# A change to a kernel

A Trainium2 kernel in raw Bass. Each change is traced through the code before it is run; then its result is given, and at the end why.

## The inputs

From the reference program:

~~~python
kernel_name = 'mk_adj_ffn_d2_adj_r2_b73b27'
~~~

The reference program's inputs, by name, type and shape:

~~~text
x: float32 [512, 128]
adj: int32 [512, 512]
L0_gnn_h_neigh: float32 [512, 128]
L0_gnn_Wq: float32 [128, 128]
L0_gnn_bq: float32 [128]
L0_gnn_Wk: float32 [128, 128]
L0_gnn_bk: float32 [128]
L0_gnn_Wv: float32 [128, 128]
L0_gnn_bv: float32 [128]
L0_gnn_Wo: float32 [128, 128]
L0_gnn_bo: float32 [128]
L0_gnn_E: float32 [2, 128]
L0_ffn_W1: float32 [128, 512]
L0_ffn_b1: float32 [512]
L0_ffn_Wg: float32 [512, 8]
L0_ffn_bg: float32 [8]
L0_ffn_Wd: float32 [8, 512, 128]
L0_ffn_bd: float32 [8, 128]
L1_gnn_Wq: float32 [128, 128]
L1_gnn_Wk: float32 [128, 128]
L1_ffn_Wg: float32 [128, 8]
L1_ffn_bg: float32 [8]
L1_ffn_W1: float32 [8, 128, 512]
L1_ffn_b1: float32 [8, 512]
L1_ffn_W2: float32 [8, 512, 128]
L1_ffn_b2: float32 [8, 128]
~~~

## The kernel

This version passes the check below. Parts that the changes do not touch are left out, as marked.

~~~python
from contextlib import ExitStack
import concourse.bass as bass
from concourse import mybir
F32 = mybir.dt.float32
F32R = mybir.dt.float32r
BF16 = mybir.dt.bfloat16
I32 = mybir.dt.int32
U32 = mybir.dt.uint32
ALU = mybir.AluOpType
ACT = mybir.ActivationFunctionType
AX = mybir.AxisListType.X
P = 128
N = 512
T = N // P
D = 128
H = 8
# ... lines 17 to 19 left out
HID = 512
KT = HID // P
E = 8
EH = E // 2
LN_EPS = 1e-5
COS_EPS = 1e-4
# ... lines 26 to 28 left out
BLOCK = 32
# ... lines 30 to 43 left out
N_ROWS = _place(ROWS, [("bv", 2 * P), ("bo", D), ("bg0", E), ("bg1", E), ("iota", E)])
N_CHUNKS = 2 * KT + 2 * E
# ... lines 46 to 52 stand in the diff
PROJ = {"k0": 2, "k1": 3, "q0": 5, "k": 6, "q": 7}
PROJ_NO = {name: i for i, name in enumerate(PROJ)}
V_BANKS = [2, 3]
MT_BANKS = [4, 5, 7, 3]
# ... lines 57 to 63 stand in the diff
        def sem(name):
            return ctx.enter_context(nc.semaphore(name))
        ps = ctx.enter_context(nc.psum_tensor("ps", [P, 8, 512], F32))
        x_sb = sb("x_sb", [P, T, D])
# ... lines 68 to 74 stand in the diff
        w_lo = sb("w_lo", [P, SLOTS, 512], F32R)
        mask = sb("mask", [P, T, N], BF16)
        maskT = sb("maskT", [P, T, N], BF16)
        identb = sb("identb", [P, P], BF16)
        sel = sb("sel", [P, E, P], F32R)
# ... lines 80 to 83 left out
        big = sb("big", [P, 16, 512])
        h_hi = sb("h_hi", [P, KT, 512], F32R)
        h_lo = sb("h_lo", [P, KT, 512], F32R)
        xbo = sb("xbo", [P, T, D])
        x1 = sb("x1", [P, T, D])
        x2 = sb("x2", [P, T, D])
        x3 = sb("x3", [P, T, D])
        xf = sb("xf", [P, T, D])
        f_sb = sb("f_sb", [P, T, D + 2])
        xn = sb("xn", [P, T, D])
        xT = sb("xT", [P, N])
        xT_hi = sb("xT_hi", [P, N], F32R)
        xT_lo = sb("xT_lo", [P, N], F32R)
        attn = sb("attn", [P, T, D])
# ... lines 98 to 103 stand in the diff
        base = sb("base", [P, N_POWERS])
        root = sb("root", [P, N_POWERS])
# ... lines 106 to 109 left out
        rec = sb("rec", [P, 2 * H])
        logit = sb("logit", [P, T, E])
        top = sb("top", [P, T, E])
        topi = sb("topi", [P, T, E], U32)
        topf = sb("topf", [P, T, E])
# ... lines 115 to 121 stand in the diff
        ss = sb("ss", [P, T, 2])
# ... lines 123 to 130 stand in the diff
        proj_hi = h_hi[:, 0:2, :]
# ... lines 132 to 138 stand in the diff
            a, b = EARLY[name]
            w = (b - a) // n
            return early_sb[:, a + i * w:a + (i + 1) * w]
        def l_(name, i=0, n=1):
            a, b = LATE[name]
            w = (b - a) // n
            return late_sb[:, a + i * w:a + (i + 1) * w]
        def early_cols(first, last):
            return slice(EARLY[first][0], EARLY[last][1])
        def r_(name):
            return rows_sb[:, ROWS[name][0]:ROWS[name][1]]
        def tok(t):
            return slice(t * P, (t + 1) * P)
        ident = e_("ident")
        names = """ld_x ld_base ld_all ld_keys ld_wv ld_late ld_rows ld_bias st_out
            mask_made msg_made identb_made sel_made ln1 ln2 ln4 fr
# ... lines 155 to 170 stand in the diff
            old = c - SLOTS
            if old < 0:
                return
            if old < WD_CHUNKS:
                eng.wait_ge(S["gm2"], 2 * T)
            elif (old - WD_CHUNKS) % 2 == 0:
                eng.wait_ge(S["h_mm"], KT * ((old - WD_CHUNKS) // 2 + 1))
            else:
                eng.wait_ge(S["y_mm"], (old - WD_CHUNKS) // 2 + 1)
        @block.sync
        def _(sp):
            sp.dma_start(x_sb[:, :, :], x.rearrange("(t p) d -> p t d", p=P)).then_inc(S["ld_x"], 16)
            c = early_cols("e1", "wk0")
            sp.dma_start(early_sb[:, c], early[:, c]).then_inc(S["ld_keys"], 16)
            c = early_cols("ident", "wq0")
            sp.dma_start(early_sb[:, c], early[:, c]).then_inc(S["ld_base"], 16)
            c = early_cols("wk", "fb1")
            sp.dma_start(early_sb[:, c], early[:, c]).then_inc(S["ld_all"], 16)
# ... lines 189 to 191 left out
            sp.dma_start(early_sb[:, c], early[:, c]).then_inc(S["ld_wv"], 16)
            for t in range(1, T):
                sp.dma_start(adj_sb[:, t, :], adj_t[t]).then_inc(ld_adj[t], 16)
            def stack(dst, src, p):
                sp.dma_start(dst.bitcast(F32), src.bitcast(F32)).then_inc(stacked[p], 16)
            for p in range(1, PAIRS):
                for part_, blocks in ((proj_hi, (0, 2)), (proj_lo, (1,))):
                    sp.wait_ge(S["pr_hi" if part_ is proj_hi else "pr_lo"], PROJ_NO["k"] + 1)
                    sp.wait_ge(S["zeroed_k"], 1)
# ... lines 201 to 206 left out
                sp.wait_ge(S["pr_hi"], PROJ_NO["q"] + 1)
                for b in range(2):
                    stack(q_st[b * BLOCK:(b + 1) * BLOCK, p, :], proj_hi[src, 1, :], p)
# ... lines 210 to 216 stand in the diff
                    sp.wait_ge(S["split"], c - STAGES + 1)
                sp.dma_start(stage[:, c % STAGES, :], chunks[c]).then_inc(ld_stage[c % STAGES], 16)
        @block.gpsimd
        def _(pool):
            nc.gpsimd.memset(minus_half[:, :], -0.5)
            nc.gpsimd.memset(one_row[:, :], 1.0)
            nc.gpsimd.memset(k_st[0:3 * BLOCK, 2:H, :].bitcast(F32), 0.0).then_inc(S["zeroed_k"], 1)
# ... lines 224 to 227 left out
            nc.gpsimd.memset(wT_st[:, :].bitcast(F32), 0.0).then_inc(S["zeroed"], 1)
            def power(name):
                a, b = POWER[name]
                pool.wait_ge(S["power_in"], POWER_NO[name] + 1)
                nc.gpsimd.tensor_tensor(root[:, a:b], base[:, a:b], minus_half[:, 0:b - a], ALU.pow)\
                    .then_inc(S["power_out"], 1)
            def split(c):
                pool.wait_ge(ld_stage[c % STAGES], 16 * (c // STAGES + 1))
                chunk_free(pool, c)
                raw, hi, lo = stage[:, c % STAGES, :], w_hi[:, c % SLOTS, :], w_lo[:, c % SLOTS, :]
# ... lines 238 to 247 stand in the diff
            def add_part(e):
# ... lines 249 to 254 stand in the diff
                if c == 0:
                    pool.wait_ge(S["ld_late"], 16)
                    wg = l_("wg0").rearrange("p (k e) -> p k e", k=KT)
                    nc.gpsimd.tensor_scalar(wg_st[:, :, 0:E], wg, 1.0, 0.0, ALU.mult, ALU.add)\
                        .then_inc(S["wg_hi"], 1)
# ... lines 260 to 283 stand in the diff
                split(c)
            for e in range(2, E - 1):
                add_part(e)
        @block.scalar
        def _(act):
            act.dma_start(rows_sb[:, :], rows.partition_broadcast(P)).then_inc(S["ld_rows"], 16)
            act.wait_ge(S["zeroed"], 1)
            nc.scalar.activation(warm[:, :], minus_half[:, 0:1], ACT.Exp).then_inc(S["warmed"], 1)
            def key_ones(heads):
                b = slice(3 * BLOCK, 4 * BLOCK)
                col = slice(3 * BLOCK + heads.start, 3 * BLOCK + heads.stop)
                nc.scalar.copy(k_st[b, heads, :], ident[b, col].unsqueeze(2)
                               .to_broadcast([BLOCK, heads.stop - heads.start, N])).then_inc(S["ones_made"], 1)
# ... lines 297 to 315 left out
            for h in range(H):
# ... lines 317 to 326 left out
                if h == 4:
                    nc.scalar.copy(o_sb[:, :], ps[:, 7, :]).then_inc(S["o_copied"], 1)
            act.wait_ge(S["warmed"], 1)
            nc.scalar.activation(warm[:, :], warm[:, :], ACT.Gelu).then_inc(S["warmed"], 1)
            act.wait_ge(S["pv1"], 4)
            act.wait_ge(S["o_tr"], 1)
            for i in range(2):
                nc.scalar.copy(o_sb[:, half_cols(i)], ps[:, 7, half_cols(i)]).then_inc(S["o_copied"], 1)
            for i in range(2):
                act.wait_ge(S["at_tr"], i + 1)
                nc.scalar.copy(xT[:, half_cols(i)], ps[:, 2 + i, 0:2 * P]).then_inc(S["at_copied"], 1)
            for i in range(2):
                act.wait_ge(S["xT2_tr"], i + 1)
                nc.scalar.copy(xT[:, half_cols(i)], ps[:, i, 0:2 * P]).then_inc(S["xT2"], 1)
            for c in range(KT):
                act.wait_ge(S["h0_mm"], c + 1)
                nc.scalar.activation(hf[:, c, :], ps[:, 3 + c, :], ACT.Gelu,
                                     bias=e_("hb1", c, KT)).then_inc(S["h0_act"], 1)
            act.wait_ge(S["lg0_mm"], 1)
# ... lines 346 to 376 stand in the diff
                    act.wait_ge(S["h_mm"], i + 1)
                    if i >= KT:
                        act.wait_ge(S["h_lo_s"], i - KT + 1)
                    nc.scalar.activation(hf[:, c, :], ps[:, (c + 1) % 4, :], ACT.Gelu,
                                         bias=e_("fb1", i, E * KT)).then_inc(S["h_act"], 1)
            def broadcast_copy(e):
# ... lines 383 to 388 stand in the diff
            hidden(2)
            broadcast_copy(0)
# ... lines 391 to 395 left out
            for t in range(T):
                act.wait_ge(S["out_made"], t + 1)
                act.dma_start(out[tok(t), :], x3[:, t, :]).then_inc(S["st_out"], 16)
            act.wait_ge(S["st_out"], 16 * T)
        @block.vector
        def _(dve):
            steps = {"n": 0, "stats": 0}
            def then(ins):
                steps["n"] += 1
                ins.then_inc(S["chain_v"], 1)
                dve.wait_ge(S["chain_v"], steps["n"])
            def power(name):
                dve.wait_ge(S["power_out"], POWER_NO[name] + 1)
                return root[:, POWER[name][0]:POWER[name][1]]
            def statistics(src, tiles):
                for t in tiles:
                    last = nc.vector.bn_stats(out=stats[:, t, :], in_=src[:, t, :])
                last.then_inc(S["stat_made"], len(tiles))
                steps["stats"] += len(tiles)
            def variances(tiles, name):
                dve.wait_ge(S["stat_made"], steps["stats"])
                for t in tiles:
                    last = nc.vector.bn_aggr(out=mv[:, t, :], in_=stats[:, t, :])
                then(last)
                a, b = POWER[name]
                nc.vector.tensor_scalar(base[:, a:b], mv[:, tiles[0]:tiles[-1] + 1, 1], LN_EPS, None, ALU.add)\
                    .then_inc(S["power_in"], 1)
            def scaled(src, dst, tiles, name, done):
                rstd = power(name)
# ... lines 425 to 431 stand in the diff
            dve.wait_ge(S["ld_x"], 16)
            statistics(x_sb, range(T))
            variances(range(T), "ln1")
            dve.wait_ge(S["ld_keys"], 16)
            nc.vector.tensor_scalar(msgT[:, :], e_("hnT"), e_("e1"), None, ALU.add).then_inc(S["msg_made"], 1)
# ... lines 437 to 447 left out
            def row_max(p, i):
# ... lines 449 to 451 left out
                nc.vector.tensor_tensor_reduce(out=ps[:, n % 2, :], in0=ps[:, n % 2, :], in1=mask[:, t, :],
                                               scale=1.0, scalar=-3e38, op0=ALU.add, op1=ALU.max,
# ... lines 454 to 503 left out
            nc.vector.tensor_tensor(xbo[:, :, :], x_sb[:, :, :], r_("bo").unsqueeze(1).to_broadcast([P, T, D]),
                                    ALU.add)
# ... lines 506 to 511 stand in the diff
            for half in range(2):
                normalise(1, half, half)
            for i in range(2):
                dve.wait_ge(S["op_mm"], i + 1)
                nc.vector.tensor_tensor(x1[:, 2 * i:2 * i + 2, :], ps[:, 4 + i, 0:2 * P].rearrange(
                    "p (t d) -> p t d", t=2), xbo[:, 2 * i:2 * i + 2, :], ALU.add).then_inc(S["x1_made"], 1)
# ... lines 518 to 522 left out
            nc.vector.tensor_copy(den[:, 0:1], rec[:, 0:1]).then_inc(S["lone_made"], 1)
            for c in range(KT):
                dve.wait_ge(S["h0_act"], c + 1)
                nc.vector.tensor_copy(h_hi[:, c, :], hf[:, c, :]).then_inc(S["h0_hi"], 1)
                dve.wait_ge(S["h0_hi"], c + 1)
                nc.vector.tensor_tensor(h_lo[:, c, :], hf[:, c, :], h_hi[:, c, :], ALU.subtract)\
                    .then_inc(S["h0_lo"], 1)
            def logits_top(x_, bias, x_lo=None):
                then(nc.vector.tensor_tensor(logit[:, :, :], x_, bias.unsqueeze(1).to_broadcast([P, T, E]), ALU.add))
                if x_lo is not None:
                    then(nc.vector.tensor_tensor(logit[:, :, :], logit[:, :, :], x_lo, ALU.add))
                for t in range(T):
                    last = nc.vector.max(out=top[:, t, :], in_=logit[:, t, :])
                then(last)
# ... lines 537 to 541 left out
            dve.wait_ge(S["lg0_tr"], 1)
            lg = ps[:, 6, 0:2 * T * E].rearrange("p (t e) -> p t e", t=T)
            logits_top(lg[:, :, 0:E], r_("bg0"), lg[:, :, E:2 * E])
            nc.vector.tensor_tensor(prob[:, :, :], logit[:, :, :], top[:, :, 0:1].to_broadcast([P, T, E]),
                                    ALU.subtract).then_inc(S["lg0_shift"], 1)
# ... lines 547 to 549 left out
            then(nc.vector.reciprocal(prec[:, :], psum_[:, :]))
            for t in range(T):
                last = nc.vector.tensor_scalar(gate[:, t, 0:E], r_("iota"), topf[:, t, 0:1], prec[:, t:t + 1],
# ... lines 553 to 596 stand in the diff
                    dve.wait_ge(S["h_act"], i + 1)
                    if e >= 1:
                        dve.wait_ge(S["y_mm"], e)
                    nc.vector.tensor_copy(h_hi[:, c, :], hf[:, c, :]).then_inc(S["h_hi_s"], 1)
                    dve.wait_ge(S["h_hi_s"], i + 1)
# ... lines 602 to 609 stand in the diff
                dve.wait_ge(S["lg1_tanh"], 1)
                nc.vector.tensor_scalar(w01[:, :, 0], psum_[:, :], -0.5, 0.5, ALU.mult, ALU.add)
                then(nc.vector.tensor_scalar(w01[:, :, 1], psum_[:, :], 0.5, 0.5, ALU.mult, ALU.add))
                for t in range(T):
                    last = nc.vector.tensor_scalar(oh[:, t, :], r_("iota"), topf[:, t, 1:2], w01[:, t, 1:2],
                                                   ALU.is_equal, ALU.mult)
                    nc.vector.tensor_scalar(prob[:, t, :], r_("iota"), topf[:, t, 0:1], w01[:, t, 0:1],
                                            ALU.is_equal, ALU.mult)
                then(nc.vector.tensor_copy(den[:, 0:1], rec[:, 0:1]))
                for b in (0, BLOCK):
# ... lines 620 to 629 stand in the diff
                if e >= 3:
                    dve.wait_ge(S["acc_made"], e - 1)
                dst = acc[:, :] if e == 0 else part[:, e % 2, :]
                ins = nc.vector.tensor_tensor(dst, ps[:, 4 + e % 2, :], wb[:, e, :], ALU.mult)
                ins.then_inc(S["part_made"], 1)
                if e == 0:
                    dve.wait_ge(S["part_made"], 1)
                    nc.vector.tensor_copy(den[:, 0:1], rec[:, 0:1]).then_inc(S["acc_made"], 1)
# ... lines 638 to 652 left out
        def _(pe):
            def mm(out_, lhsT, rhs, start=True, stop=True):
# ... lines 655 to 661 stand in the diff
                pe.wait_ge(S["ld_rows"], 16)
                pe.wait_ge(S["zeroed"], 1)
# ... lines 664 to 805 left out
            def three_terms(out_, a_hi, a_lo, b_hi, b_lo, start, stop):
                mm(out_, a_hi, b_hi, start=start, stop=False)
# ... lines 808 to 845 stand in the diff
                    mm(ps[0:2 * E, 7, :], wg_st[:, k, :], h_hi[:, k, :], k == 0, False)
                    last = mm(ps[0:2 * E, 7, :], wg_st[:, k, :], h_lo[:, k, :], False, k == KT - 1)
                last.then_inc(S["lg0_mm"], 1)
            def logits_back(_):
                pe.wait_ge(S["lg0_copied"], 1)
                for t in range(T):
# ... lines 852 to 895 stand in the diff
                return (WD_CHUNKS + 2 * e + 1) % SLOTS
# ... lines 897 to 909 stand in the diff
                    pe.wait_ge(S["part_made"], e - 1)
                s = w2_slot(e)
                for c in range(KT):
                    pe.wait_ge(S["h_lo_s"], e * KT + c + 1)
                    last = three_terms(ps[:, 4 + e % 2, :], w_hi[:, s, tok(c)], w_lo[:, s, tok(c)], h_hi[:, c, :],
                                       h_lo[:, c, :], c == 0, c == KT - 1)
                last.then_inc(S["y_mm"], 1)
            def broadcast_weights(e):
# ... lines 918 to 933 stand in the diff
            pe.wait_ge(S["sel_made"], 1)
            broadcast_weights(0)
            broadcast_weights(1)
            expert_out(1)
            for e in range(3, E + 1):
                if e < E:
                    hidden(e)
                broadcast_weights(e - 1)
# ... lines 942 to 948 stand in the diff
            pe.wait_ge(S["part_made"], E)
            for t in range(T):
                last = mm(ps[:, 6, tok(t)], part[:, (E - 1) % 2, tok(t)], ident, False, t == T - 1)
            last.then_inc(S["fin_mm"], 1)
def _layout(inputs):
# ... lines 954 to 972 left out
    sel = np.zeros((P, E, P), f)
    for e in range(E):
        sel[e, e] = sel[BLOCK + e, e] = 1.0
    early = {
# ... lines 977 to 991 left out
    late = {
# ... lines 993 to 999 left out
    rows = {
# ... lines 1001 to 1006 left out
    return {
        "x": g["x"],
        "adj": g["adj"],
# ... lines 1010 to 1016 stand in the diff
    import numpy as np
# ... lines 1018 to 1029 left out
~~~

## The check

Each version is built for the chip and then run in the instruction-level simulator with its race detector on. The run must end, and the outputs must be finite and agree with the reference within bounds. A version can fail by a data race, a semaphore race, a deadlock, NaN or inf, wrong values, a read of memory that it has not written, or a refusal by the build. The simulator fills memory that was never written with NaN and refuses most reads of bytes that still belong to an earlier tile.

## Change 1, to the kernel above

~~~diff
--- before.py
+++ after.py
@@ -46,7 +46,8 @@
 WD_CHUNKS = 2 * KT
 SLOTS = 12
 STAGES = 4
-POWERS = [("ln1", T), ("ln2a", 2), ("ln2b", 2), ("f0", 1), ("f1", 1), ("f2", 1), ("f3", 1), ("ln4", T)]
+POWERS = [("ln1", T), ("ln2a", 2), ("ln2b", 2), ("f0", 1), ("f1", 1), ("f2", 1), ("f3", 1),
+          ("ln4a", 2), ("ln4b", 2)]
 POWER = {}
 N_POWERS = _place(POWER, POWERS)
 POWER_NO = {name: i for i, (name, _) in enumerate(POWERS)}
@@ -57,7 +58,8 @@
 A_LEAD = 3
 STACK_DMAS = 9
 WARM0 = 10
-def build(nc, x, adj, early, late, rows, biases, chunks, out):
+EARLY_SPLITS = 5
+def build(nc, x, adj, early, late, rows, bd, b2, chunks, out):
     with ExitStack() as ctx:
         def sb(name, shape, dt=F32):
             return ctx.enter_context(nc.sbuf_tensor(name, shape, dt))
@@ -68,7 +70,8 @@
         early_sb = sb("early_sb", [P, N_EARLY])
         late_sb = sb("late_sb", [P, N_LATE])
         rows_sb = sb("rows_sb", [P, N_ROWS])
-        bias_sb = sb("bias_sb", [E, 2 * D])
+        b2_sb = sb("b2_sb", [E, D])
+        bd_st = sb("bd_st", [P, E * D], F32R)
         stage = sb("stage", [P, STAGES, 512])
         adj_sb = stage[:, :, :].bitcast(I32)
         w_hi = sb("w_hi", [P, SLOTS, 512], F32R)
@@ -98,6 +101,8 @@
         o_sb = sb("o_sb", [P, N])
         acc = o_sb
         part = sb("part", [P, 2, N])
+        bd_sb = part[0:2 * BLOCK, :, :].rearrange("p a b -> p (a b)")
+        idle = sb("idle", [P, P], BF16)
         squares = sb("squares", [P, 2 * T, D], BF16)
         stats = sb("stats", [P, T, 6])
         mv = sb("mv", [P, T, 2])
@@ -115,7 +120,6 @@
         prob = sb("prob", [P, T, E])
         psum_ = sb("psum_", [P, T])
         gate = sb("gate", [P, T, 64])
-        gateT = sb("gateT", [E, N])
         wT_st = sb("wT_st", [P, N], F32R)
         w01 = sb("w01", [P, T, 2])
         oh = sb("oh", [P, T, E])
@@ -123,8 +127,10 @@
         rs = sb("rs", [P, T, 2])
         prec = sb("prec", [P, T])
         warm = sb("warm", [P, 1])
+        wg1_st = sb("wg1_st", [P, 2 * E], F32R)
         wg_st = sb("wg_st", [P, KT, 2 * E], F32R)
         lgT = sb("lgT", [2 * E, N])
+        gateT = lgT[0:E, :]
         one_row = sb("one_row", [1, P])
         lone = sb("lone", [P, T])
         diag = xbo
@@ -132,7 +138,7 @@
         proj_lo = h_lo[:, 0:2, :]
         hf = big[:, 0:KT, :]
         prob2 = big[:, 0:T, :]
-        kqn = big[:, 4:6, :].rearrange("p a (b c) -> p (a b) c", c=2 * D)
+        kqn = big[:, 4, :].rearrange("p (b c) -> p b c", c=D)
         kqT = big[:, 6:8, :]
         wb = big[:, 8:16, :]
         def e_(name, i=0, n=1):
@@ -155,16 +161,17 @@
             pr_mm pr_hi pr_lo v_mm v_made xT1_tr xT1 mt_tr mt_made
             sa rowmax negm_made nm_tr nm_in sb_mm exp1 pv1 o_copied o_tr o_normed
             at_tr at_copied op_mm x1_made xT2_tr xT2 h0_mm h0_act h0_hi h0_lo lg0_mm lg0_shift lg0_exp gate0
-            g0_tr g0_copied bd_mm gm2 combined xbd_made
-            lone_made diag_made f_tr f_copied kq_mm kq_ss kq_max kq_root kq_normed kq_tr kq_copied at2_mm exp2 pv2 x3_made
+            gm2 combined xc_made
+            lone_made diag_made f_tr f_copied kq_mm q_copied kq_ss kq_max kq_root kq_normed kq_tr kq_copied at2_mm exp2 pv2 x3_made
             xT4_tr xT4_hi xT4_lo xT4 h_mm h_act h_hi_s h_lo_s y_mm lg1_mm lg1_d lg1_tanh gate1
             w_tr w_st wb_mm wb_made part_made acc_made fin_mm out_made
-            power_in power_out split wd_free w1_free w2_free chain_v chain_g pool_chain zeroed zeroed_k zeroed_w ones_made wg_hi wg_made lg0_copied lg0_tr warmed stat_made""".split()
+            power_in power_out split wd_free w1_free w2_free chain_v chain_g pool_chain zeroed zeroed_k zeroed_w ones_made wg_hi wg_made wg1_hi wg1_made bd_hi bd_made ld_bd lg1_copied lg1_tr fs_made lg0_copied lg0_tr warmed stat_made""".split()
         S = {n: sem(n) for n in names}
         ld_adj = [sem(f"ld_adj{t}") for t in range(T)]
         stacked = [sem(f"stacked{p}") for p in range(PAIRS)]
         ld_stage = [sem(f"ld_stage{i}") for i in range(STAGES)]
         block = ctx.enter_context(nc.Block())
+        old, new = slice(0, (T - 1) * P), slice((T - 1) * P, N)
         def half_cols(i):
             return slice(2 * i * P, 2 * (i + 1) * P)
         def chunk_free(eng, c):
@@ -210,7 +217,8 @@
                 sp.wait_ge(S["pr_lo"], PROJ_NO["q"] + 1)
                 stack(q_st[2 * BLOCK:3 * BLOCK, p, :], proj_lo[src, 1, :], p)
             sp.dma_start(late_sb[:, :], late).then_inc(S["ld_late"], 16)
-            sp.dma_start(bias_sb[:, :], biases).then_inc(S["ld_bias"], 16)
+            sp.dma_start(bd_sb, bd.partition_broadcast(2 * BLOCK)).then_inc(S["ld_bd"], 16)
+            sp.dma_start(b2_sb[:, :], b2).then_inc(S["ld_bias"], 16)
             sp.wait_ge(S["mask_made"], T)
             for c in range(N_CHUNKS):
                 if c >= STAGES:
@@ -238,10 +246,7 @@
                 nc.gpsimd.tensor_scalar(hi, raw, 1.0, 0.0, ALU.mult, ALU.add).then_inc(S["pool_chain"], 1)
                 pool.wait_ge(S["pool_chain"], c + 1)
                 nc.gpsimd.tensor_tensor(lo, raw, hi, ALU.subtract).then_inc(S["split"], 1)
-            pool.wait_ge(S["zeroed"], 1)
             def norms(t):
-                pool.wait_ge(S["kq_ss"], t + 1)
-                nc.gpsimd.tensor_scalar(rs[:, t, :], ss[:, t, :], COS_EPS ** 2, None, ALU.max).then_inc(S["kq_max"], 1)
                 pool.wait_ge(S["kq_max"], t + 1)
                 nc.gpsimd.tensor_tensor(rs[:, t, :], rs[:, t, :], minus_half[:, 0:2], ALU.pow)\
                     .then_inc(S["kq_root"], 1)
@@ -249,6 +254,7 @@
                 pool.wait_ge(S["part_made"], e + 1)
                 pool.wait_ge(S["acc_made"], e)
                 nc.gpsimd.tensor_tensor(acc[:, :], acc[:, :], part[:, e % 2, :], ALU.add).then_inc(S["acc_made"], 1)
+            pool.wait_ge(S["zeroed"], 1)
             power("ln1")
             for c in range(SLOTS):
                 split(c)
@@ -260,24 +266,25 @@
                     pool.wait_ge(S["wg_hi"], 1)
                     nc.gpsimd.tensor_tensor(wg_st[:, :, E:2 * E], wg, wg_st[:, :, 0:E], ALU.subtract)\
                         .then_inc(S["wg_made"], 1)
+                    nc.gpsimd.tensor_scalar(wg1_st[:, 0:E], l_("wg1"), 1.0, 0.0, ALU.mult, ALU.add)\
+                        .then_inc(S["wg1_hi"], 1)
+                    pool.wait_ge(S["wg1_hi"], 1)
+                    nc.gpsimd.tensor_tensor(wg1_st[:, E:2 * E], l_("wg1"), wg1_st[:, 0:E], ALU.subtract)\
+                        .then_inc(S["wg1_made"], 1)
             power("ln2a")
             power("ln2b")
             pool.wait_ge(S["lone_made"], 1)
             for t in range(T):
                 last = nc.gpsimd.tensor_tensor(diag[:, t, :], ident, lone[:, t:t + 1].to_broadcast([P, P]), ALU.mult)
             last.then_inc(S["diag_made"], 1)
-            power("f0")
-            power("f1")
-            norms(0)
-            power("f2")
-            norms(1)
-            power("f3")
-            norms(2)
-            norms(3)
-            for c in range(SLOTS, SLOTS + 4):
+            for t in range(T):
+                power(f"f{t}")
+                norms(t)
+            for c in range(SLOTS, SLOTS + EARLY_SPLITS):
                 split(c)
-            power("ln4")
-            for c in range(SLOTS + 4, N_CHUNKS - 2):
+            power("ln4a")
+            power("ln4b")
+            for c in range(SLOTS + EARLY_SPLITS, N_CHUNKS - 2):
                 split(c)
             add_part(1)
             for c in range(N_CHUNKS - 2, N_CHUNKS):
@@ -346,31 +353,45 @@
             nc.scalar.copy(lgT[:, :], ps[0:2 * E, 7, :]).then_inc(S["lg0_copied"], 1)
             act.wait_ge(S["lg0_shift"], 1)
             nc.scalar.activation(prob[:, :, :], prob[:, :, :], ACT.Exp).then_inc(S["lg0_exp"], 1)
-            for t in range(T):
+            def features_copy(t):
                 act.wait_ge(S["f_tr"], t + 1)
-                nc.scalar.copy(xT[:, tok(t)], ps[:, 4, 0:P]).then_inc(S["f_copied"], 1)
+                nc.scalar.copy(xT[:, tok(t)], ps[:, 7, 0:P]).then_inc(S["f_copied"], 1)
+            def lengths(t):
                 act.wait_ge(S["kq_mm"], t + 1)
                 for i in range(2):
                     last = nc.scalar.activation(squares[:, 2 * t + i, :], ps[:, 5, i * D:(i + 1) * D], ACT.Square,
                                                 accum_out=ss[:, t, i:i + 1])
                 last.then_inc(S["kq_ss"], 1)
+                nc.scalar.copy(kqT[:, 1, tok(t)], ps[:, 5, 2 * D:3 * D]).then_inc(S["q_copied"], 1)
+            def keys_normed(t):
                 act.wait_ge(S["kq_root"], t + 1)
-                for i in range(2):
-                    last = nc.scalar.activation(kqn[:, t, i * D:(i + 1) * D], ps[:, 5, i * D:(i + 1) * D], ACT.Copy,
-                                                scale=rs[:, t, i:i + 1])
-                last.then_inc(S["kq_normed"], 1)
+                nc.scalar.activation(kqn[:, t, :], ps[:, 5, 0:D], ACT.Copy, scale=rs[:, t, 0:1])\
+                    .then_inc(S["kq_normed"], 1)
                 act.wait_ge(S["kq_tr"], t + 1)
-                nc.scalar.copy(kqT[:, :, tok(t)], ps[:, 6, 0:2 * P].rearrange("p (a b) -> p a b", a=2))\
-                    .then_inc(S["kq_copied"], 1)
-            for j in range(T):
-                act.wait_ge(S["at2_mm"], j + 1)
-                nc.scalar.activation(prob2[:, j, :], ps[:, j, :], ACT.Exp).then_inc(S["exp2"], 1)
+                nc.scalar.copy(kqT[:, 0, tok(t)], ps[:, 6, 0:P]).then_inc(S["kq_copied"], 1)
+            def attend(i, j, bank, cols):
+                act.wait_ge(S["at2_mm"], i + 1)
+                nc.scalar.activation(prob2[:, j, cols], ps[:, bank, cols], ACT.Exp, scale=rs[:, j, 1:2])\
+                    .then_inc(S["exp2"], 1)
+            for t in range(T - 1):
+                features_copy(t)
+                lengths(t)
+                keys_normed(t)
+            t = T - 1
+            attend(0, 0, 2, old)
+            features_copy(t)
+            attend(1, 1, 3, old)
+            lengths(t)
+            attend(2, 2, 4, old)
+            keys_normed(t)
+            attend(3, t, 7, slice(0, N))
+            for j in range(t):
+                attend(4 + j, j, 2 + j, new)
             act.wait_ge(S["warmed"], 2)
             nc.scalar.activation(warm[:, :], warm[:, :], ACT.Gelu).then_inc(S["warmed"], 1)
-            act.wait_ge(S["xT4_tr"], 1)
-            nc.scalar.copy(xT_hi[:, :], ps[:, 0, :]).then_inc(S["xT4_hi"], 1)
-            act.wait_ge(S["xT4_lo"], 1)
-            nc.scalar.copy(xT[:, :], ps[:, 0, :]).then_inc(S["xT4"], 1)
+            for i in range(2):
+                act.wait_ge(S["xT4_tr"], i + 1)
+                nc.scalar.copy(xT_hi[:, half_cols(i)], ps[:, 4 + i, 0:2 * P]).then_inc(S["xT4_hi"], 1)
             def hidden(e):
                 for c in range(KT):
                     i = e * KT + c
@@ -383,6 +404,8 @@
                 act.wait_ge(S["wb_mm"], e + 1)
                 nc.scalar.copy(wb[:, e, :], ps[:, 6 + e % 2, :]).then_inc(S["wb_made"], 1)
             hidden(0)
+            act.wait_ge(S["lg1_mm"], 1)
+            nc.scalar.copy(lgT[:, :], ps[0:2 * E, 6, :]).then_inc(S["lg1_copied"], 1)
             act.wait_ge(S["lg1_d"], 1)
             nc.scalar.activation(psum_[:, :], psum_[:, :], ACT.Tanh, scale=0.5).then_inc(S["lg1_tanh"], 1)
             hidden(1)
@@ -425,7 +448,8 @@
                 for i, t in enumerate(tiles):
                     nc.vector.tensor_scalar(dst[:, t, 0:D], src[:, t, :], mv[:, t, 0:1], rstd[:, i:i + 1],
                                             ALU.subtract, ALU.mult).then_inc(done, 1)
-            nc.vector.memset(squares[:, 0, :], 0.0).then_inc(S["zeroed_w"], 1)
+            nc.vector.memset(idle[:, :], 0.0).then_inc(S["zeroed_w"], 1)
+            nc.vector.memset(bd_st[2 * BLOCK:P, :].bitcast(F32), 0.0).then_inc(S["zeroed_w"], 1)
             def normalise_rows(src, dst, tiles, name, done):
                 variances(tiles, name)
                 scaled(src, dst, tiles, name, done)
@@ -506,6 +530,11 @@
             dve.wait_ge(S["ld_late"], 16)
             nc.vector.tensor_copy(sel[:, :, :], l_("sel").rearrange("p (e m) -> p e m", e=E))\
                 .then_inc(S["sel_made"], 1)
+            both, low = slice(0, 2 * BLOCK), slice(BLOCK, 2 * BLOCK)
+            dve.wait_ge(S["ld_bd"], 16)
+            then(nc.vector.tensor_copy(bd_st[both, :], bd_sb))
+            nc.vector.tensor_tensor(bd_st[low, :], bd_sb[low, :], bd_st[low, :], ALU.subtract)\
+                .then_inc(S["bd_made"], 1)
             nc.vector.tensor_scalar(lone[:, :], mx[:, :, 0], LEAST_MAX, None, ALU.is_lt)
             for half in range(2):
                 normalise(0, half, 7)
@@ -553,44 +582,59 @@
                                                ALU.is_equal, ALU.mult)
             last.then_inc(S["gate0"], 1)
             dve.wait_ge(S["gate0"], 1)
-            dve.wait_ge(S["g0_tr"], 1)
-            nc.vector.tensor_copy(gateT[:, :], ps[0:E, 6, :]).then_inc(S["g0_copied"], 1)
-            dve.wait_ge(S["bd_mm"], 1)
-            nc.vector.tensor_tensor(x1[:, :, :], x1[:, :, :], ps[:, 7, :].rearrange("p (t d) -> p t d", t=T),
-                                    ALU.add).then_inc(S["xbd_made"], 1)
-            dve.wait_ge(S["xbd_made"], 1)
-            def combine(t):
-                for half in range(2):
-                    dve.wait_ge(S["gm2"], 2 * t + half + 1)
-                    for e in range(half * EH, (half + 1) * EH):
-                        ins = nc.vector.scalar_tensor_tensor(
-                            out=x2[:, t, :], in0=ps[:, 2 * (t % 2) + half, (e % EH) * D:(e % EH + 1) * D],
-                            scalar=gate[:, t, e:e + 1], in1=(x1 if e == 0 else x2)[:, t, :],
-                            op0=ALU.mult, op1=ALU.add)
-                        if e < E - 1:
-                            then(ins)
-                ins.then_inc(S["combined"], 1)
-                dve.wait_ge(S["combined"], t + 1)
+            def combine(t, half):
+                dve.wait_ge(S["gm2"], 2 * t + half + 1)
+                for e in range(half * EH, (half + 1) * EH):
+                    ins = nc.vector.scalar_tensor_tensor(
+                        out=x2[:, t, :], in0=ps[:, 2 * ((t + 1) % 2) + half, (e % EH) * D:(e % EH + 1) * D],
+                        scalar=gate[:, t, e:e + 1], in1=(x1 if e == 0 else x2)[:, t, :],
+                        op0=ALU.mult, op1=ALU.add)
+                    if e < E - 1:
+                        then(ins)
+                if half:
+                    ins.then_inc(S["combined"], 1)
+                    dve.wait_ge(S["combined"], t + 1)
+            def bound(t):
+                dve.wait_ge(S["kq_ss"], t + 1)
+                a = POWER[f"f{t}"][0]
+                nc.vector.scalar_tensor_tensor(out=rs[:, t, :], in0=base[:, a:a + 1].to_broadcast([P, 2]),
+                                               scalar=COS_EPS ** 2, in1=ss[:, t, :], op0=ALU.mult, op1=ALU.max)\
+                    .then_inc(S["kq_max"], 1)
             for t in range(T):
-                combine(t)
+                combine(t, 0)
+                if t:
+                    scaled(x2, f_sb, [t - 1], f"f{t - 1}", S["fr"])
+                    bound(t - 1)
+                combine(t, 1)
                 statistics(x2, [t])
-                normalise_rows(x2, f_sb, [t], f"f{t}", S["fr"])
+                variances([t], f"f{t}")
+                nc.vector.tensor_scalar(xn[:, t, :], x2[:, t, :], mv[:, t, 0:1], None, ALU.subtract)\
+                    .then_inc(S["xc_made"], 1)
+            scaled(x2, f_sb, [T - 1], f"f{T - 1}", S["fr"])
+            bound(T - 1)
             dve.wait_ge(S["fr"], T)
-            then(nc.vector.scalar_tensor_tensor(out=xf[:, :, :], in0=f_sb[:, :, 0:D], scalar=0.5, in1=x2[:, :, :],
-                                                op0=ALU.mult, op1=ALU.add))
-            dve.wait_ge(S["pv2"], T)
-            then(nc.vector.reciprocal(rec[:, 0:T], ps[:, 4:8, D]))
-            for t in range(T + 1):
-                if t < T:
-                    nc.vector.scalar_tensor_tensor(out=x3[:, t, :], in0=ps[:, 4 + t, 0:D], scalar=rec[:, t:t + 1],
+            nc.vector.scalar_tensor_tensor(out=xf[:, :, :], in0=f_sb[:, :, 0:D], scalar=0.5, in1=x2[:, :, :],
+                                           op0=ALU.mult, op1=ALU.add).then_inc(S["fs_made"], 1)
+            dve.wait_ge(S["fs_made"], 1)
+            for i in range(2):
+                dve.wait_ge(S["pv2"], i + 1)
+                a = ps[:, i, 0:2 * (D + 2)].rearrange("p (t d) -> p t d", t=2)
+                tiles = [2 * i, 2 * i + 1]
+                then(nc.vector.reciprocal(rec[:, 2 * i:2 * i + 2], a[:, :, D]))
+                for k, t in enumerate(tiles):
+                    nc.vector.scalar_tensor_tensor(out=x3[:, t, :], in0=a[:, k, 0:D], scalar=rec[:, t:t + 1],
                                                    in1=xf[:, t, :], op0=ALU.mult, op1=ALU.add)\
                         .then_inc(S["x3_made"], 1)
-                if t >= 1:
-                    dve.wait_ge(S["x3_made"], t)
-                    statistics(x3, [t - 1])
-            normalise_rows(x3, xn, range(T), "ln4", S["ln4"])
-            dve.wait_ge(S["xT4_hi"], 1)
-            nc.vector.tensor_tensor(xT_lo[:, :], ps[:, 0, :], xT_hi[:, :], ALU.subtract).then_inc(S["xT4_lo"], 1)
+                for t in tiles:
+                    dve.wait_ge(S["x3_made"], t + 1)
+                    statistics(x3, [t])
+                variances(tiles, "ln4a" if i == 0 else "ln4b")
+            scaled(x3, xn, [0, 1], "ln4a", S["ln4"])
+            scaled(x3, xn, [2, 3], "ln4b", S["ln4"])
+            for i in range(2):
+                dve.wait_ge(S["xT4_hi"], i + 1)
+                nc.vector.tensor_tensor(xT_lo[:, half_cols(i)], ps[:, 4 + i, 0:2 * P], xT_hi[:, half_cols(i)],
+                                        ALU.subtract).then_inc(S["xT4_lo"], 1)
             def split_hidden(e):
                 for c in range(KT):
                     i = e * KT + c
@@ -602,8 +646,9 @@
                     nc.vector.tensor_tensor(h_lo[:, c, :], hf[:, c, :], h_hi[:, c, :], ALU.subtract)\
                         .then_inc(S["h_lo_s"], 1)
             def routing():
-                dve.wait_ge(S["lg1_mm"], 1)
-                logits_top(ps[:, 6, 0:T * E].rearrange("p (t e) -> p t e", t=T), r_("bg1"))
+                dve.wait_ge(S["lg1_tr"], 1)
+                lg = ps[:, 7, 0:2 * T * E].rearrange("p (t e) -> p t e", t=T)
+                logits_top(lg[:, :, 0:E], r_("bg1"), lg[:, :, E:2 * E])
                 nc.vector.tensor_tensor(psum_[:, :], top[:, :, 1], top[:, :, 0], ALU.subtract)\
                     .then_inc(S["lg1_d"], 1)
                 top_numbers()
@@ -620,10 +665,10 @@
                     last = nc.vector.tensor_tensor(gate[:, :, b:b + E], prob[:, :, :], oh[:, :, :], ALU.add)
                 last.then_inc(S["gate1"], 1)
                 dve.wait_ge(S["w_tr"], 1)
-                then(nc.vector.tensor_copy(wT_st[0:64, :], ps[0:64, 7, :]))
-                nc.vector.tensor_copy(gateT[:, :], ps[0:E, 7, :])
+                then(nc.vector.tensor_copy(wT_st[0:64, :], ps[0:64, 6, :]))
+                nc.vector.tensor_copy(gateT[:, :], ps[0:E, 6, :])
                 b = slice(BLOCK, 2 * BLOCK)
-                nc.vector.tensor_tensor(wT_st[b, :], ps[b, 7, :], wT_st[b, :], ALU.subtract).then_inc(S["w_st"], 1)
+                nc.vector.tensor_tensor(wT_st[b, :], ps[b, 6, :], wT_st[b, :], ALU.subtract).then_inc(S["w_st"], 1)
             def weigh(e):
                 dve.wait_ge(S["y_mm"], e + 1)
                 dve.wait_ge(S["wb_made"], e + 1)
@@ -655,7 +700,7 @@
                 return nc.tensor.matmul(out_, lhsT, rhs, start=start, stop=stop, skip_group_check=True)
             def keep_warm(count, bank):
                 for _ in range(count):
-                    mm(ps[:, bank, :], squares[:, 0, :], squares[:, 0, :].unsqueeze(1).to_broadcast([P, 4, P]))
+                    mm(ps[:, bank, :], idle[:, :], idle[:, :].unsqueeze(1).to_broadcast([P, 4, P]))
             def project(name, w, src):
                 mm(ps[:, PROJ[name], :], w, src).then_inc(S["pr_mm"], 1)
             def values(i):
@@ -808,38 +853,61 @@
                 mm(out_, a_hi, b_lo, start=False, stop=False)
                 return mm(out_, a_lo, b_hi, start=False, stop=stop)
             def experts_tile(t, after):
+                bank = 2 * ((t + 1) % 2)
                 if t >= 2:
                     pe.wait_ge(S["combined"], t - 1)
                 for half in range(2):
+                    mm(ps[:, bank + half, :], sel[:, 0, :], bd_st[:, half * EH * D:(half + 1) * EH * D], True, False)
                     for k in range(KT):
                         c = 2 * k + half
-                        if t == 0:
-                            pe.wait_ge(S["h0_lo"], k + 1)
-                            pe.wait_ge(S["split"], c + 1)
-                        last = three_terms(ps[:, 2 * (t % 2) + half, :], h_hi[:, k, tok(t)], h_lo[:, k, tok(t)],
-                                           w_hi[:, c, :], w_lo[:, c, :], k == 0, k == KT - 1)
+                        last = three_terms(ps[:, bank + half, :], h_hi[:, k, tok(t)], h_lo[:, k, tok(t)],
+                                           w_hi[:, c, :], w_lo[:, c, :], False, k == KT - 1)
                         if k == KT - 1:
                             last.then_inc(S["gm2"], 1)
                         for at, step, tile in after:
                             if at == half * KT + k:
                                 step(tile)
+            def first_tile():
+                pe.wait_ge(S["split"], WD_CHUNKS)
+                pe.wait_ge(S["sel_made"], 1)
+                pe.wait_ge(S["bd_made"], 1)
+                for half in range(2):
+                    if half:
+                        pe.wait_ge(S["h0_act"], 1)
+                    mm(ps[:, 2 + half, :], sel[:, 0, :], bd_st[:, half * EH * D:(half + 1) * EH * D], True, False)
+                def low(k):
+                    pe.wait_ge(S["h0_lo"], k + 1)
+                    for half in range(2):
+                        last = mm(ps[:, 2 + half, :], h_lo[:, k, tok(0)], w_hi[:, 2 * k + half, :], False, k == KT - 1)
+                        if k == KT - 1:
+                            last.then_inc(S["gm2"], 1)
+                for k in range(KT):
+                    pe.wait_ge(S["h0_hi"], k + 1)
+                    for half in range(2):
+                        for w in (w_hi, w_lo):
+                            mm(ps[:, 2 + half, :], h_hi[:, k, tok(0)], w[:, 2 * k + half, :], False, False)
+                    if k:
+                        low(k - 1)
+                low(KT - 1)
             def features_back(t):
-                pe.wait_ge(S["fr"], t + 1)
-                if t:
+                pe.wait_ge(S["xc_made"], t + 1)
+                if t == 0:
+                    pe.wait_ge(S["lg0_copied"], 1)
+                else:
                     pe.wait_ge(S["f_copied"], t)
-                nc.tensor.transpose(ps[:, 4, 0:P], f_sb[:, t, 0:D], ident).then_inc(S["f_tr"], 1)
+                nc.tensor.transpose(ps[:, 7, 0:P], xn[:, t, :], ident).then_inc(S["f_tr"], 1)
             def keys_queries(t):
                 pe.wait_ge(S["f_copied"], t + 1)
                 if t:
                     pe.wait_ge(S["kq_normed"], t)
-                mm(ps[:, 5, 0:2 * D], xT[:, tok(t)], l_("wkq")).then_inc(S["kq_mm"], 1)
-            def keys_queries_back(t):
+                    pe.wait_ge(S["q_copied"], t)
+                mm(ps[:, 5, 0:2 * D], xT[:, tok(t)], l_("wkq"))
+                mm(ps[:, 5, 2 * D:3 * D], l_("wkq")[:, D:2 * D], xT[:, tok(t)]).then_inc(S["kq_mm"], 1)
+            def keys_back(t):
                 pe.wait_ge(S["kq_normed"], t + 1)
                 if t:
                     pe.wait_ge(S["kq_copied"], t)
-                for i in range(2):
-                    last = nc.tensor.transpose(ps[:, 6, i * P:(i + 1) * P], kqn[:, t, i * D:(i + 1) * D], ident)
-                last.then_inc(S["kq_tr"], 1)
+                nc.tensor.transpose(ps[:, 6, 0:P], kqn[:, t, :], ident).then_inc(S["kq_tr"], 1)
             def logits(_):
                 pe.wait_ge(S["wg_made"], 1)
                 for k in range(KT):
@@ -852,44 +920,63 @@
                     last = nc.tensor.transpose(ps[:, 6, t * 2 * E:(t + 1) * 2 * E], lgT[:, tok(t)],
                                                ident[0:2 * E, 0:2 * E])
                 last.then_inc(S["lg0_tr"], 1)
-            def gates_back(_):
-                pe.wait_ge(S["gate0"], 1)
-                for t in range(T):
-                    last = nc.tensor.transpose(ps[0:E, 6, tok(t)], gate[:, t, 0:E], ident)
-                last.then_inc(S["g0_tr"], 1)
-            def gated_bias(_):
-                pe.wait_ge(S["g0_copied"], 1)
-                pe.wait_ge(S["ld_bias"], 16)
-                for t in range(T):
-                    last = mm(ps[:, 7, tok(t)], gateT[:, tok(t)], bias_sb[:, 0:D])
-                last.then_inc(S["bd_mm"], 1)
-            experts_tile(0, [(3, logits, 0), (5, logits_back, 0)])
-            experts_tile(1, [(1, gates_back, 0), (2, gated_bias, 0)])
-            experts_tile(2, [(0, features_back, 0), (2, keys_queries, 0), (6, keys_queries_back, 0)])
-            experts_tile(3, [(0, features_back, 1), (2, keys_queries, 1), (6, keys_queries_back, 1)])
-            for t in range(2, T):
-                features_back(t)
-                keys_queries(t)
-                keys_queries_back(t)
+            def attention(j, bank, cols):
+                mm(ps[:, bank, cols], identb[:, :], maskT[:, j, cols], stop=False)
+                mm(ps[:, bank, cols], kqT[:, 1, tok(j)], kqT[:, 0, cols], start=False).then_inc(S["at2_mm"], 1)
+            def pv_out(t):
+                return ps[:, t // 2, (t % 2) * (D + 2):(t % 2 + 1) * (D + 2)]
+            def own_features(t):
+                mm(pv_out(t), diag[:, t, :], f_sb[:, t, :], t % 2 == 0, False)
+            def propagate(t, j):
+                return mm(pv_out(t), prob2[:, j, tok(t)], f_sb[:, j, :], False, t % 2 == 1 and j == T - 1)
+            first_tile()
+            logits(0)
+            experts_tile(1, [(1, logits_back, 0)])
+            experts_tile(2, [(5, features_back, 0), (6, keys_queries, 0)])
+            experts_tile(3, [(0, keys_back, 0), (1, features_back, 1), (2, keys_queries, 1), (4, keys_back, 1),
+                             (5, features_back, 2), (6, keys_queries, 2)])
+            last_tile = T - 1
+            keys_back(2)
+            pe.wait_ge(S["kq_copied"], last_tile)
+            attention(0, 2, old)
+            features_back(last_tile)
+            attention(1, 3, old)
+            attention(2, 4, old)
+            keys_queries(last_tile)
             pe.wait_ge(S["combined"], T)
+            pe.wait_ge(S["diag_made"], 1)
+            pe.wait_ge(S["fr"], last_tile)
+            for t in (0, 1):
+                own_features(t)
+            for j in range(last_tile):
+                pe.wait_ge(S["exp2"], j + 1)
+                for t in (0, 1):
+                    propagate(t, j)
+                if j == 0:
+                    own_features(2)
+                    pe.wait_ge(S["fr"], T)
+                    own_features(3)
+                propagate(2, j)
+            keys_back(last_tile)
             pe.wait_ge(S["kq_copied"], T)
-            for j in range(T):
-                mm(ps[:, j, :], identb[:, :], maskT[:, j, :], stop=False)
-                mm(ps[:, j, :], kqT[:, 1, tok(j)], kqT[:, 0, :], start=False).then_inc(S["at2_mm"], 1)
-            pe.wait_ge(S["diag_made"], 1)
-            pe.wait_ge(S["xbd_made"], 1)
-            for t in range(T):
-                mm(ps[:, 4 + t, 0:D + 2], diag[:, t, :], f_sb[:, t, :], True, False)
-            for j in range(T):
-                pe.wait_ge(S["exp2"], j + 1)
-                for t in range(T):
-                    last = mm(ps[:, 4 + t, 0:D + 2], prob2[:, j, tok(t)], f_sb[:, j, :], False, j == T - 1)
-                    if j == T - 1:
-                        last.then_inc(S["pv2"], 1)
-            for t in range(T):
-                pe.wait_ge(S["ln4"], t + 1)
-                last = nc.tensor.transpose(ps[:, 0, tok(t)], xn[:, t, :], ident)
-            last.then_inc(S["xT4_tr"], 1)
+            attention(last_tile, 7, slice(0, N))
+            for j in range(last_tile):
+                attention(j, 2 + j, new)
+            pe.wait_ge(S["exp2"], T)
+            for t in range(last_tile):
+                last = propagate(t, last_tile)
+                if t == 1:
+                    last.then_inc(S["pv2"], 1)
+            last = propagate(last_tile, last_tile)
+            for j in range(last_tile):
+                pe.wait_ge(S["exp2"], T + j + 1)
+                last = mm(pv_out(last_tile), prob2[:, j, new], f_sb[:, j, :], False, j == last_tile - 1)
+            last.then_inc(S["pv2"], 1)
+            for i in range(2):
+                for t in (2 * i, 2 * i + 1):
+                    pe.wait_ge(S["ln4"], t + 1)
+                    last = nc.tensor.transpose(ps[:, 4 + i, (t % 2) * P:(t % 2 + 1) * P], xn[:, t, :], ident)
+                last.then_inc(S["xT4_tr"], 1)
             def w1_slot(e):
                 return (WD_CHUNKS + 2 * e) % SLOTS
             def w2_slot(e):
@@ -897,13 +984,17 @@
             def hidden(e):
                 pe.wait_ge(S["split"], WD_CHUNKS + 2 * e + 1)
                 s = w1_slot(e)
-                for c in range(KT):
-                    if e:
-                        pe.wait_ge(S["h_act"], (e - 1) * KT + c + 1)
-                    elif c == KT - 1:
-                        pe.wait_ge(S["xT4"], 1)
-                    three_terms(ps[:, (c + 1) % 4, :], w_hi[:, s, tok(c)], w_lo[:, s, tok(c)], xT_hi[:, :],
-                                xT_lo[:, :], True, True).then_inc(S["h_mm"], 1)
+                for i in range(2 if e == 0 else 1):
+                    cols = half_cols(i) if e == 0 else slice(0, N)
+                    for c in range(KT):
+                        if e:
+                            pe.wait_ge(S["h_act"], (e - 1) * KT + c + 1)
+                        elif c == 0:
+                            pe.wait_ge(S["xT4_lo"], i + 1)
+                        last = three_terms(ps[:, (c + 1) % 4, cols], w_hi[:, s, tok(c)], w_lo[:, s, tok(c)],
+                                           xT_hi[:, cols], xT_lo[:, cols], True, True)
+                        if e or i:
+                            last.then_inc(S["h_mm"], 1)
             def expert_out(e):
                 pe.wait_ge(S["split"], WD_CHUNKS + 2 * e + 2)
                 if e >= 2:
@@ -918,16 +1009,19 @@
                 if e >= 2:
                     pe.wait_ge(S["wb_made"], e - 1)
                 mm(ps[:, 6 + e % 2, :], sel[:, e, :], wT_st[:, :]).then_inc(S["wb_mm"], 1)
-            pe.wait_ge(S["xT4_lo"], 1)
             hidden(0)
+            pe.wait_ge(S["wg1_made"], 1)
+            mm(ps[0:2 * E, 6, :], wg1_st[:, :], xT_hi[:, :], True, False)
+            mm(ps[0:2 * E, 6, :], wg1_st[:, :], xT_lo[:, :], False, True).then_inc(S["lg1_mm"], 1)
+            hidden(1)
+            pe.wait_ge(S["lg1_copied"], 1)
             for t in range(T):
-                last = mm(ps[:, 6, t * E:(t + 1) * E], xT[:, tok(t)], l_("wg1"))
-            last.then_inc(S["lg1_mm"], 1)
-            hidden(1)
+                last = nc.tensor.transpose(ps[:, 7, t * 2 * E:(t + 1) * 2 * E], lgT[:, tok(t)], ident[0:2 * E, 0:2 * E])
+            last.then_inc(S["lg1_tr"], 1)
             expert_out(0)
             pe.wait_ge(S["gate1"], 1)
             for t in range(T):
-                last = nc.tensor.transpose(ps[0:64, 7, tok(t)], gate[:, t, :], ident)
+                last = nc.tensor.transpose(ps[0:64, 6, tok(t)], gate[:, t, :], ident)
             last.then_inc(S["w_tr"], 1)
             hidden(2)
             pe.wait_ge(S["w_st"], 1)
@@ -942,7 +1036,7 @@
                 expert_out(e - 1)
             pe.wait_ge(S["wb_made"], E)
             for t in range(T):
-                mm(ps[:, 6, tok(t)], gateT[:, tok(t)], bias_sb[:, D:2 * D], t == 0, False)
+                mm(ps[:, 6, tok(t)], gateT[:, tok(t)], b2_sb[:, :], t == 0, False)
             pe.wait_ge(S["acc_made"], E - 1)
             for t in range(T):
                 mm(ps[:, 6, tok(t)], acc[:, tok(t)], ident, False, False)
@@ -1010,7 +1104,8 @@
         "early": np.concatenate([early[k] for k in EARLY], axis=1),
         "late": np.concatenate([late[k] for k in LATE], axis=1),
         "rows": np.concatenate([rows[k] for k in ROWS]),
-        "biases": np.concatenate([g["L0_ffn_bd"], g["L1_ffn_b2"]], axis=1),
+        "bd": g["L0_ffn_bd"].reshape(-1),
+        "b2": g["L1_ffn_b2"],
         "chunks": np.concatenate([wd, w12], axis=0),
     }
 def kernel(**inputs):
~~~

### Trace

1. Hunks in order.
- POWERS splits ln4 into ln4a and ln4b.
- `biases` becomes `bd` and `b2`. New: `b2_sb` [8,128], `bd_st` [128,1024], `bd_sb` (over `part`), `idle`, `wg1_st`. `gateT` moves into `lgT[0:E]`; `kqn` shrinks to big[:,4].
- Semaphores go in and out; g0_tr, g0_copied, bd_mm and xbd_made disappear.
- SP loads bd (ld_bd) and b2 (ld_bias).
- Pool: `norms` loses its max, wg1 is split, five early splits.
- ACT: `lengths`, `keys_normed`, `attend`, xT_hi by halves, lgT copied for lg1.
- DVE: bd split, halved `combine`, `bound`, centred xn, pv2 in two steps.
- PE: bias matmul inside the expert groups, `first_tile`, block attention in banks 2, 3, 4 and 7, pv in banks 0 and 1, hidden(0) by halves, lg1 through bank 6, gate transposes in bank 6, final bias from `b2_sb`.

2. POWERS: 4+2+2+4+2+2 = 16 columns, as before. DVE's power_in order is ln1, ln2a, ln2b, f0 to f3, ln4a, ln4b; Pool calls `power` in that same order. Counts 8 and 9 fit the last two.

3. Is the bias value right? `bd_st[both]` holds the rounded value in rows 0 to 63, and rows 32 to 63 become the remainder; rows 64 to 127 are memset. `sel[e, e] = sel[BLOCK + e, e] = 1.0` with e=0 sums rows 0 and 32, giving hi+lo. The gate then multiplies product and bias together in `combine`. PE waits sel_made and bd_made; the memset is earlier on DVE's FIFO. `bd_sb` is 64 x 1024 in `part`, which `weigh` writes only much later on the same DVE. The bytes are safe.

4. first_tile: t=0 uses banks 2 and 3, matching `2 * ((t + 1) % 2)`. Bank 3 held h0 chunk 0, and `pe.wait_ge(S["h0_act"], 1)` covers its read. Each k has hi·hi, hi·lo and lo·hi after the bias start. gm2 reaches 2. Tiles 1, 2, 3 use banks 0/1, 2/3, 0/1, with combined ≥1 and ≥2 for the last two.

5. Could the interleaving deadlock? Tile 2 reaches features_back(0), needing xc_made 1, which follows combine(0,1). DVE then runs combine(1,0) (gm2 3), scaled f0, and bound(0), needing kq_ss 1; PE gives kq_mm 1 inside tile 2 with no further DVE wait. Pool's kq_root 1 releases ACT; keys_back(0) in tile 3 gives kq_tr 1. The middle trip: keys_back(1) needs bound(1), which sits after combine(2,0), gm2 5, already done. The last: keys_queries(3) needs f_copied 4, and ACT reaches that copy after attend(0), whose attention(0) PE issued first. keys_back(3) follows exp2 3, and attend(2) precedes keys_normed(3). The order closes.

6. Centred instead of normalised rows: q and k grow by sqrt(var+eps), and `bound` uses base·COS_EPS² as floor, which is the same clamp rescaled. `bound` reads base after `scaled` waited power_out, so the write is ordered. The mask is now multiplied by rs[:,j,1] as well; its value is in left-out lines, so how negative it stays cannot be checked.

7. Block attention. Banks 2 and 3 were last read by combine(2,·), and features_back(2) waited xc_made 3 after those. The `new` columns restart banks 2 to 4 only after exp2 ≥3. Bank 7 is free after f_copied 4. In pv, own_features(0) starts bank 0; own_features(1) finds its bits clear and overwrites, as the Trainium skill (PSUM — Partial Sum Buffer) says a matmul without first_mm does. Bank 1 follows likewise. pv2 1 releases bank 0 while PE goes on in bank 1.

8. xT4: banks 4 and 5 are free through exp2 7 and kq_normed 4. hidden(0) restarts each bank for the second column half, with nothing left to accumulate in the first; h_mm counts only the second pass and reaches 4. lg1: bank 6 is copied by ACT, then transposed into bank 7; the gate transposes use bank 6 after lg1_copied. DVE writes `gateT` in lgT after w_tr, which is later than PE's lgT reads.

9. Pool splits 12 to 16 have old = 0 to 4, so they wait gm2 8. c=20 needs h_mm 4, c=21 y_mm 1, both reachable.

10. Removed blocks and their waits. gates_back carried gate0, now needed only by DVE itself. gated_bias carried g0_copied and `pe.wait_ge(S["ld_bias"], 16)`. What else waits for ld_bias? `b2_sb` is written by `sp.dma_start(b2_sb[:, :], b2).then_inc(S["ld_bias"], 16)` and read by `mm(ps[:, 6, tok(t)], gateT[:, tok(t)], b2_sb[:, :], t == 0, False)`. Before that read PE waits wb_made, h_lo_s, split, part_made, gate1 and w_st; no printed line names ld_bias. Before the change, one wait in gated_bias also covered the final read of the second half of `bias_sb`.

11. Can another wait order it? ld_bd belongs to the DMA issued just before. The chunk DMAs come after on the SP queue, and their ld_stage counts reach PE through split. The Trainium skill (DMA: Bandwidth & Descriptors) says completion is not FIFO per issuing engine, and names the DMA's own full semaphore as the ordering an author has. The same page says each increment is strongly ordered after earlier writes of its engine, so a 16-engine chunk would in practice find b2 landed. That is a property of the engines, not an edge built through b2's semaphore. PE lines 664 to 805 are left out; a second ld_bias wait there cannot be seen, and the passing code needed none.

12. Weighing. Schedules, banks, counts and algebra close on the printed lines. What remains is the PE read of `b2_sb` with its DMA wait deleted. In time the load finishes long before, so the value would be right, but no printed wait on that DMA's own semaphore stands before the matmul. The forecast is a data race on `b2_sb`; the doubt is whether later DMAs on the queue count as ordering.

Verdict before the run: it fails with a data race (chance of passing: 36 in 100).

### Result

The version failed with a semaphore race.

~~~text
SemaphoreRace: The program ends on core 0 but no engine of the core is ordered after these semaphore increments. Wait for each on core 0 before the program ends (a plain Pool drain also waits for Pool's own DMAs):
  semaphore $107 ld_bias: SP (I-108) (incremented it to 16)
~~~

## Trying a fix

Step 10 found it: deleting `gated_bias` removed the printed ld_bias wait. The message's $107, raised to 16 by SP's I-108, is that `b2_sb` load, now unawaited at the end. PE must wait for 16 before its only printed `b2_sb` read, which also orders the data.

~~~diff
--- before.py
+++ after.py
@@ -1035,4 +1035,5 @@
                 broadcast_weights(e - 1)
                 expert_out(e - 1)
+            pe.wait_ge(S["ld_bias"], 16)
             pe.wait_ge(S["wb_made"], E)
             for t in range(T):
~~~

PE now follows the full count of 16, so the increment has an engine ordered after it and `b2_sb` is loaded before the matmul. SP issues that load before its mask_made wait and all chunk loads, so no cycle arises. The message names no other semaphore. The remaining doubt is a fault it hid, chiefly wrong values from the mask now scaled by `rs[:, j, 1:2]`. Chance of passing: 86 in 100.

The patched version passed the check.

The run confirms that the restored wait closes the semaphore race and brings no deadlock; the patched version was not run on a chip. It also answers the try's doubt: outputs stayed within bounds with the mask scaled by `rs[:, j, 1:2]`. The patch cures the fault with one wait and undoes no part of the change. No run tested the other hunks alone, so none is proven singly.

## Why change 1 failed

The check's message gives the deciding rule: before the program ends, some engine must be ordered after a DMA's semaphore increment. Before the change, the wait in `gated_bias` met it, and covered both halves of `bias_sb`.

On a chip the bytes are likely safe, so likely only the checker objects (not run). The Trainium skill (DMA: Bandwidth & Descriptors) says that an HWDGE copy uses the lowest-numbered k engines. It also says that a semaphore write lands only after every earlier write of its engine. The 128-partition chunk loads follow on SP, and `ld_stage`, through `split`, reaches PE before the final matmuls. That order is incidental to `b2_sb`.

The trace in hindsight. Step 10 found the place: it asked "What else waits for ld_bias?" and saw no printed wait left. Step 12 went wrong. It forecast "a data race on `b2_sb`" and weighed only the read of the bytes. It never asked what becomes of an increment for which nothing waits.

Two facts on the page pointed the other way. `.then_inc(S["ld_bias"], 16)` had lost its one printed consumer, and the check lists a semaphore race separately from a data race. Step 11 had also worked out that later chunk counts follow the `b2` writes on each engine. Step 11 itself set that aside as not being an edge, and step 12 kept it only as a doubt; the run reported no data race, though whether the checker counts that order is not shown.

The counts in steps 2, 4 and 9 hold: 16 power columns, `gm2` 8, `h_mm` 4 for c=20 and `y_mm` 1 for c=21. The trace named no second fault, and the patched version showed none.

To carry over. When a change removes a block holding the only wait on a DMA's semaphore but keeps the DMA, check two things: whether the read of its bytes is still ordered, and whether some engine is still ordered after the increment before the program ends.
